# A change to a kernel

A Trainium2 kernel in raw Bass. Each change is traced through the code before it is run; then its result is given, and at the end why.

## The inputs

From the reference program:

~~~python
kernel_name = 'mk_seq_preln_d2_jaxref_r8_099da6'
~~~

The reference program's inputs, by name, type and shape:

~~~text
L0_attn_u: float32 [1, 2048, 128]
L0_attn_W_in: float32 [1064, 128]
L0_attn_conv_w: float32 [288, 1, 4]
L0_attn_conv_b: float32 [288]
L0_attn_dt_bias: float32 [8]
L0_attn_A_log: float32 [8]
L0_attn_D_param: float32 [8]
L0_attn_ln_gamma: float32 [256]
L0_attn_ln_beta: float32 [256]
L0_attn_W_gate: float32 [256, 256]
L0_attn_b_gate: float32 [256]
L0_attn_W_out: float32 [128, 512]
L0_ffn_ln1_w: float32 [128]
L0_ffn_ln1_b: float32 [128]
L0_ffn_ln2_w: float32 [128]
L0_ffn_ln2_b: float32 [128]
L0_ffn_Wqkv: float32 [128, 384]
L0_ffn_bqkv: float32 [384]
L0_ffn_Wo: float32 [128, 128]
L0_ffn_bo: float32 [128]
L0_ffn_gate_W: float32 [128, 8]
L0_ffn_fc1_w: float32 [8, 512, 128]
L0_ffn_fc1_b: float32 [8, 512]
L0_ffn_fc2_w: float32 [8, 128, 512]
L0_ffn_fc2_b: float32 [8, 128]
L1_attn_in_proj_w: float32 [128, 512]
L1_attn_in_proj_b: float32 [512]
L1_attn_conv_w: float32 [256, 1, 4]
L1_attn_conv_b: float32 [256]
L1_attn_x_proj_w: float32 [256, 288]
L1_attn_x_proj_b: float32 [288]
L1_attn_dt_proj_w: float32 [16, 256]
L1_attn_dt_proj_b: float32 [256]
L1_attn_D: float32 [256]
L1_attn_out_proj_w: float32 [256, 128]
L1_attn_out_proj_b: float32 [128]
L1_ffn_w1_w: float32 [512, 128]
L1_ffn_w1_s: float32 [512]
L1_ffn_w2_w: float32 [512, 128]
L1_ffn_w2_s: float32 [512]
L1_ffn_h1_w: float32 [512, 512]
L1_ffn_h1_s: float32 [512]
L1_ffn_h2_w: float32 [512, 512]
L1_ffn_h2_s: float32 [512]
L1_ffn_w3_w: float32 [128, 512]
L1_ffn_w3_s: float32 [128]
~~~

## The kernel

This version passes the check below. Parts that the changes do not touch are left out, as marked.

~~~python
from contextlib import ExitStack
import concourse.bass as bass
from concourse import mybir
F32 = mybir.dt.float32
F32R = mybir.dt.float32r
BF16 = mybir.dt.bfloat16
ALU = mybir.AluOpType
ACT = mybir.ActivationFunctionType
AX = mybir.AxisListType
P = 128
T = 2048
D = 128
BLK = 512
NB = T // BLK
TPB = BLK // P
NT = T // P
EPS = 1e-5
NEG = -1e30
H0, HD0, NS0, CONV = 8, 32, 16, 4
DI = 256
HA, HDA = 16, 8
NE, FF = 8, 512
FC = FF // P
# ... lines 24 to 29 left out
CS_SLOTS = 3
# ... lines 31 to 55 left out
    def wait(self, n=None):
        self.eng.wait_ge(self.sem, self.n if n is None else n)
class Fillings:
    def __init__(self, banks, names, emptied):
        self.banks, self.names, self.emptied = banks, names, emptied
        self.at = {name: n for n, name in enumerate(names)}
    def bank(self, *name):
        return self.banks[self.at[name] % len(self.banks)]
    def take(self, pe, *name):
        n = self.at[name]
        if n >= len(self.banks):
            pe.wait_ge(*self.emptied(*self.names[n - len(self.banks)]))
        return self.bank(*name)
def build(nc, a):
# ... lines 70 to 76 left out
    def sb(name, shape, dt, at=None):
        size = 4 if dt in (F32, F32R) else 2
        for s in shape[1:]:
            size *= s
        size = (size + 31) // 32 * 32
        if at is None:
            at = free[0]
            free[0] += size
        t = nc.alloc_sbuf_tensor_at(name, shape, dt, offset=at + BASE)
        t_end[name] = at + size
        return t
    t_end = {}
    BASE = (nc.sbuf_base + 31) // 32 * 32
    with ctx:
        x_tok = sb("x_tok", [P, NT, D], F32)
# ... lines 92 to 106 left out
        inner = sb("inner", [P, NT, D], F32)
# ... lines 108 to 128 left out
        dt, cs, ecs, bdec = ([sb(f"{n}_even", [P, BLK], F32)] for n in ("dt", "cs", "ecs", "bdec"))
        free[0] = max(free[0], KZ[1][2])
        cs_bc = sb("cs_bc", [P, CS_SLOTS, H0, P], F32)
# ... lines 132 to 163 left out
        qk_parts = sb("qk_parts", [P, 2, 3, BLK], BF16)
        blank = sb("blank", [P, 2, BLK], BF16)
        free[0] = max(free[0], A_NEED)
        A_END = free[0]
        wqkv_raw = sb("wqkv_raw", [P, 3, P], F32)
        nx = sb("nx", [P, BLK], F32)
# ... lines 170 to 181 left out
        for bufs, n in ((dt, "dt"), (cs, "cs"), (ecs, "ecs"), (cdec, "cdec"), (bdec, "bdec")):
            bufs.append(sb(f"{n}_odd", [P, BLK], F32))
        qk_f = sb("qk_f", [P, 2, BLK], F32)
# ... lines 185 to 191 stand in the diff
        assert free[0] <= A_END, (free[0], A_END)
        assert free[0] == P_END
        free[0] = W_END + 11776
        mx = sb("mx", [P, 16, 4], F32)
        mneg = sb("mneg", [P, 2, 16], F32)
        mrow = sb("mrow", [4, 2, 2, BLK], BF16)
# ... lines 198 to 273 left out
        bank = [psum[:, i, :] for i in range(8)]
        s_pair = [psum[:, 0:2, :], psum[:, 2:4, :]]
        S = {n: sem(n) for n in """
            ln_var ln_rstd ln_turned ln_xn pj_act pj_dve xT_lo yn_done yg_done sg_done end_act x_mixed xT_hi
# ... lines 278 to 284 stand in the diff
            gate_in1 hid_filled slot_in2 down_done hid_gated slot_in3 ew_split_hi gate_in2 moe_copied
# ... lines 286 to 291 left out
        def C(name, j=0, w=1):
            return cols[:, COL[name] + j:COL[name] + j + w]
        def ln_stats_dve(o, dve, u, src, double=False, wait=True):
# ... lines 295 to 305 left out
        def ln_apply_dve(dve, u, src, dst, which):
# ... lines 307 to 311 left out
            ins.then_inc(S["ln_xn"], 1)
# ... lines 313 to 317 left out
        def ln_pe(pe, u, out):
            pe.wait_ge(S["ln_xn"], u + 1)
# ... lines 320 to 326 left out
        G = NB * TPB
        def mixer_parts(g):
# ... lines 329 to 331 left out
            return [(what, at, n) for what, at, n in parts if 0 <= at < NB and not (what == "front" and at == 0)] \
# ... lines 333 to 339 stand in the diff
                    ("front", 2): [("pj", b, j) for j in PJ_ORDER[2:7]], ("front", 3): [("pj", b, j) for j in PJ_ORDER[7:9]],
# ... lines 341 to 347 stand in the diff
                    else (S["pj_dve"], 2 * b + j - 6)
            return {"x": (S["xT_hi"], b + 1), "yt": (S["yn_done"], 2 * b + j + 1), "yb": (S["yg_done"], 2 * b + j + 1),
                    "gate": (S["sg_done"], 2 * b + j + 1), "out": (S["end_act"], b + 1),
                    "mix": (S["x_mixed"], b + 1), "px": (S["nx_ready"], b + 1), "pq": (S["qk_evac"], 2 * b + 1),
                    "pk": (S["qk_evac"], 2 * b + 2), "pv": (S["v_done"], b + 1)}[kind]
        ring = Fillings(bank[0:3] + bank[5:7], [name for n in range(5) for name in mixer_fills("front", 0, n)] +
# ... lines 354 to 406 left out
        def end_pe(pe, b, part):
# ... lines 408 to 432 left out
            elif part == 4:
# ... lines 434 to 436 left out
                for k in range(4):
                    src = skip[:, b % 3, k, :] if k < 2 else y2[:, k - 2, :]
# ... lines 439 to 446 left out
        def front_act(o, act, b, part):
# ... lines 448 to 461 left out
            elif part == 1:
                act.wait_ge(S["conv_hist"], b + 1)
                for j in (BREP, CREP):
                    act.activation(convin[:, j - BREP, CONV - 1:], pj(j), ACT.Copy).then_inc(S["pj_act"], 1)
            elif part == 2:
                if b >= 1:
                    act.wait_ge(S["dt_done"], b)
                act.activation(dtv[:, :], pj(DTREP), ACT.Identity, bias=C("dt_bias")).then_inc(S["pj_act"], 1)
# ... lines 470 to 480 left out
                act.activation(dta[:, :], dte[:, :], ACT.Ln, bias=one[:, 0:1]).then_inc(S["dt_lnd"], 1)
            elif part == 3:
# ... lines 483 to 488 left out
                for c in range(TPB):
                    cc = slice(c * P, (c + 1) * P)
                    ins = act.activation(eb[:, cc], cs[b % 2][:, cc], ACT.Exp, scale=-1.0, bias=cs[b % 2][:, (c + 1) * P - 1:(c + 1) * P])
                ins.then_inc(S["eb_done"], 1)
                for n, j in enumerate((BREP, CREP)):
                    act.wait_ge(S["conv_done"], 2 * b + n + 1)
# ... lines 495 to 516 stand in the diff
            act.wait_ge(cs_in[g % CS_SLOTS], 16 * (g // CS_SLOTS + 1))
# ... lines 518 to 524 left out
        def chunk_pool(pool, g):
            for half in range(2):
                pool.wait_ge(S["e_done"], 2 * g + half + 1)
# ... lines 528 to 530 left out
        def end_act(act, b, part):
            if part == 1:
                if b >= 1:
                    act.wait_ge(S["y2_done"], b)
                for half in range(2):
                    act.wait_ge(S["yb_filled"], 2 * b + half + 1)
                    act.activation(yg[:, half, :], ring.bank("yb", b, half)[:, :], ACT.Identity,
                                   scale=C("gamma", half), bias=C("beta", half)).then_inc(S["yg_done"], 1)
            elif part == 3:
                for m in range(2):
                    act.wait_ge(S["gate_filled"], 2 * b + m + 1)
                    act.activation(sg[:, m, :], ring.bank("gate", b, m)[:, :], ACT.Sigmoid,
                                   bias=C("b_gate", m)).then_inc(S["sg_done"], 1)
            elif part == 4:
                act.wait_ge(S["dt_lnd"], min(b + 3, NB))
                act.wait_ge(S["out_filled"], 2 * b + 1)
                act.activation(dte[:, :], ring.bank("out", b, 0)[:, :], ACT.Copy).then_inc(S["end_act"], 1)
# ... lines 548 to 550 left out
        def conv0_dve(o, dve, b, taps):
            for k in taps:
                for j in range(2):
# ... lines 554 to 562 left out
                    else:
# ... lines 564 to 569 stand in the diff
            elif part == 2:
# ... lines 571 to 574 left out
            elif part == 3:
# ... lines 576 to 580 left out
                if b >= 2:
                    dve.wait_ge(S["cs_saved"], 16 * (b - 1))
# ... lines 583 to 632 left out
        def chunk_mid_dve(dve, g):
            s = g % 2
            for half in range(2):
                hs = slice(4 * half, 4 * half + 4)
                dve.wait_ge(S["e_causal"], 2 * g + half + 1)
                dve.tensor_tensor(mdec[:, s, hs, :], edec[:, s, hs, :],
                                  turn_b[:, 2 * P:3 * P].unsqueeze(1).broadcast_to([P, 4, P]), ALU.mult).then_inc(S["m_done"], 1)
# ... lines 640 to 653 left out
        def end_early_dve(o, dve, b, part):
            if part != 1:
                return
            for i in range(TPB):
                dve.wait_ge(S["yt_filled"], 2 * b + i // 2 + 1)
                src = ring.bank("yt", b, i // 2)[:, (i % 2) * DI:(i % 2 + 1) * DI]
                o.did(dve.bn_stats(yst[:, i, :], src))
            o.wait()
            for i in range(TPB):
# ... lines 663 to 668 stand in the diff
            for i in range(TPB):
                src = ring.bank("yt", b, i // 2)[:, (i % 2) * DI:(i % 2 + 1) * DI]
                ins = dve.tensor_scalar(yn[:, i, :], src, ymv[:, i, 0:1], ln_rs[:, 0, i:i + 1], ALU.subtract, ALU.mult)
                if i % 2:
                    ins.then_inc(S["yn_done"], 1)
        def end_late_dve(o, dve, b, part):
            if part == 5:
                dve.wait_ge(S["out_filled"], 2 * b + 2)
                xb = x_tok[:, b * TPB:(b + 1) * TPB, :]
# ... lines 678 to 684 stand in the diff
        ITEMS = [(b, grp) for b in range(NB) for grp in range(4)]
# ... lines 686 to 691 left out
        unit_base = [0]
# ... lines 693 to 727 left out
        for s, quarters in enumerate(MX_AT):
            for hh, quarter in enumerate(quarters):
                for item, n in quarter:
                    if n == len(units(item)) - 1:
# ... lines 732 to 798 stand in the diff
                o.wait()
                for i in range(TPB):
                    o.did(dve.bn_aggr(pl_mv[:, i, :], pl_st[:, i, :]))
# ... lines 802 to 808 stand in the diff
                    ins = dve.tensor_scalar(xn[:, i, :], src[:, i, :], pl_mv[:, i, 0:1], pl_rs[:, 1, i:i + 1],
                                            ALU.subtract, ALU.mult)
                ins.then_inc(S["ln_xn"], 1)
                for i in range(TPB):
# ... lines 813 to 819 stand in the diff
                dve.wait_ge(S["v_filled"], b + 1)
                v_out = v9[:, b * TPB * VW:(b + 1) * TPB * VW].rearrange("p (i h e) -> p i h e", i=TPB, e=HDA + 1)[:, :, :, 0:HDA]
                dve.tensor_tensor(v_out, prep_bank("pv", b)[:, :].rearrange("p (i h e) -> p i h e", i=TPB, e=HDA),
# ... lines 823 to 861 stand in the diff
            sp.wait_ge(S["cs_done"], NB)
            sp.wait_ge(S["pj_act"], 5 * NB)
            blank_sp(sp, 0)
            store_sp(sp, 0)
# ... lines 866 to 871 left out
            sp.wait_ge(S["cs_saved"], 16 * 3)
# ... lines 873 to 875 left out
            store_sp(sp, 1)
# ... lines 877 to 887 stand in the diff
            load_k_sp(sp, 2)
            mrow_sp(sp, 4)
            store_sp(sp, 3)
            blank_sp(sp, 3)
            mrow_sp(sp, 5)
            sp.wait_ge(parts_loaded[1], LOADS * 16)
# ... lines 894 to 897 left out
        def plan(name):
            fill_at[name] = len(fills)
            fills.append(name)
# ... lines 901 to 911 left out
        ROUTE_ACT = {2: ("nx", 0), 4: ("ex", 0), 5: ("gT", 0), 6: ("nx", 1), 8: ("ex", 1), 9: ("gT", 1),
# ... lines 913 to 921 stand in the diff
                for hh in range(4):
                    for item, n in MX_AT[s][hh]:
                        plan(("mx", item, n))
                    if (s, hh) in MROW_AT:
                        plan(("mrow", MROW_AT[s, hh]))
                if step == 1 and k >= 1:
                    plan_tail(k - 1)
                if route_at(ROUTE_PE, k, step):
# ... lines 930 to 944 stand in the diff
                    mx_pe(pe, *at)
                else:
                    mrow_pe(pe, *at)
        def early_dve(o, dve, g):
            for kind, *at in EARLY_DVE.get(g, ()):
                if kind == "mx":
                    mx_dve(dve, *at)
                    if at[1] == 15:
                        mneg_dve(o, dve, at[0])
                else:
                    mrow_dve(dve, *at)
        def fill_bank(*name):
            return early.bank(*name) if name in early.at else ring_m[fill_at[name] % 3]
# ... lines 958 to 969 left out
        def take(pe, *name):
            if name in early.at:
                if early.at[name] == 0:
                    pe.wait_ge(S["y_done"], G)
                return early.take(pe, *name)
            n = fill_at[name]
            if n >= 3:
                pe.wait_ge(*emptied(fills[n - 3]))
            return ring_m[n % 3]
        LAST_BANK = {"tok": 0, "back": 1, "att": 2, "route_x": 3, "route_lg": 3, "route_gT": 3}
        def tail_bank(kind, at):
            last = at == (15 if kind == "tok" else NB - 1)
            return bank[LAST_BANK[kind]] if last else fill_bank(kind, at)
        def tail_take(pe, kind, at):
            last = at == (15 if kind == "tok" else NB - 1)
            return bank[LAST_BANK[kind]] if last else take(pe, kind, at)
        def mx_pe(pe, k, n):
            b, h, i, c = units(k)[n]
            if n == 0 and k % 4 == 0:
                pe.wait_ge(parts_loaded[b % 2], LOADS * 16 * (b // 2 + 1))
# ... lines 990 to 996 stand in the diff
            ins.then_inc(S["mx_filled"], 1)
        def mx_dve(dve, k, n):
            b, h, i, c = units(k)[n]
            w = BLK if c < b else (i + 1) * P
            dve.wait_ge(S["mx_filled"], unit_base[k] + n + 1)
            if n == 0 and k >= 1:
                dve.wait_ge(S["mneg_done"], 2 * k)
            dve.tensor_reduce(mx[:, 4 * i + h % 4, c:c + 1], fill_bank("mx", k, n)[:, 0:w], AX.X, ALU.max).then_inc(S["mx_read"], 1)
        def mneg_dve(o, dve, k):
            b = ITEMS[k][0]
            dve.wait_ge(S["mx_read"], unit_base[k + 1])
            if k >= 2:
                dve.wait_ge(S["mrow_filled"], k - 1)
            dve.tensor_reduce(mneg[:, k % 2, :], mx[:, :, 0:b + 1], AX.X, ALU.max).then_inc(S["mneg_done"], 1)
# ... lines 1011 to 1018 left out
        def mrow_dve(dve, k):
# ... lines 1020 to 1022 left out
            src = fill_bank("mrow", k)[0:4, :]
            dve.tensor_copy(mrow[:, k % 2, 0, :], src).then_inc(S["mrow_done"], 1)
            dve.wait_ge(S["mrow_done"], 2 * k + 1)
            dve.tensor_tensor(mrow[:, k % 2, 1, :], src, mrow[:, k % 2, 0, :], ALU.subtract).then_inc(S["mrow_done"], 1)
        def mrow_sp(sp, k):
            b, grp = ITEMS[k]
            sp.wait_ge(S["mrow_done"], 2 * k + 2)
            for hh in range(4):
                h = 4 * grp + hh
                for n in range(2):
                    r = 64 * (h % 2) + M_ROW + n
                    sp.dma_start(qa[r:r + 1, b, h // 2, :], mrow[hh:hh + 1, k % 2, n, :]).then_inc(m_loaded[k % 4], 16)
# ... lines 1035 to 1037 left out
        def scores_pe(pe, k, kp, hh):
# ... lines 1039 to 1043 left out
            for j in range(2):
                kt = 2 * kp + j
# ... lines 1046 to 1052 stand in the diff
            ins.then_inc(S["s_scores"], 1)
        def probs_act(act, k, kp, hh):
# ... lines 1055 to 1060 left out
            _, lo = q_lo(b, 2 * kp)
            act.activation(probs[:, st % 2, hh, :, lo:], s_pair[n % 2][:, :, lo:], ACT.Exp, scale=SCALE).then_inc(S["p_done"], 1)
        def values_pe(pe, k, kp, j):
            b, grp = ITEMS[k]
            st = step_base[k] + kp
            pe.wait_ge(S["p_done"], 4 * st + 4)
            if kp == 0 and j == 0 and k >= 1:
# ... lines 1068 to 1073 stand in the diff
            for hh in range(4):
                at = kt * VW + (4 * grp + hh) * (HDA + 1)
# ... lines 1076 to 1096 left out
        def tail_att_pe(pe, b):
            out = tail_take(pe, "att", b)
            pe.wait_ge(S["back_copied"], b + 1)
            for i in range(TPB):
                tt = slice(i * P, (i + 1) * P)
                ins = pe.matmul(out[:, tt], o_fm[:, tt], wo[:, :], start=True, stop=True)
            ins.then_inc(S["att_filled"], 1)
        def attention_pe(pe):
            for k, (b, grp) in enumerate(ITEMS):
                steps = 2 * (b + 1)
                pe.wait_ge(m_loaded[k % 4], 8 * 16 * (k // 4 + 1))
                for step in range(steps):
# ... lines 1109 to 1118 left out
                    if step == 1 and k >= 1:
                        tail_pe(pe, k - 1)
# ... lines 1121 to 1127 stand in the diff
            act.wait_ge(S["pv_done"], step_base[k + 1])
            if k >= 1:
                act.wait_ge(S["tok_filled"], k)
            act.activation(o_sb[:, :], bank[7][:, :], ACT.Copy).then_inc(S["o_copied"], 1)
        def attention_act(act):
            for k, (b, grp) in enumerate(ITEMS):
                for kp in range(2 * (b + 1)):
                    for hh in range(4):
# ... lines 1136 to 1143 stand in the diff
                        split_weights_act(act, 0)
# ... lines 1145 to 1150 left out
        def tail_tok_dve(dve, k):
# ... lines 1152 to 1158 left out
            dve.reciprocal(rden[:, k % 2, :, :, :], tok[:, :, :, HDA:HDA + 1]).then_inc(S["rden_done"], 1)
# ... lines 1160 to 1172 left out
        def attention_dve(o, dve):
            for k in range(16):
                for step in range(2 * (ITEMS[k][0] + 1)):
                    for hh in range(4):
# ... lines 1177 to 1180 left out
                        if (step_base[k] + step, hh) in MROW_AT:
                            mrow_dve(dve, MROW_AT[step_base[k] + step, hh])
# ... lines 1183 to 1189 stand in the diff
                            route_norm_dve(o, dve, b)
# ... lines 1191 to 1883 left out
        def net_act(act):
            act.wait_ge(S["c_mixed"], NB)
            net_hi_act(act, 0)
            for b in range(NB):
# ... lines 1888 to 1896 left out
                for l, scale in enumerate(("h1_s", "h2_s")):
                    for m in range(HC):
                        act.wait_ge(S["f_filled"], FPB * b + 2 * HC + HC * l + m + 1)
                        act.wait_ge(S["f_split"], 3 * HC * b + HC * l + m + 1)
                        src = net_fill.bank("h1" if l == 0 else "h2", b, m)[:, :]
# ... lines 1902 to 1909 left out
        def net_norm_dve(o, dve, b):
            src = x_tok[:, b * TPB:(b + 1) * TPB, :]
# ... lines 1912 to 1917 left out
        def net_add_dve(dve, b):
            src = x_tok[:, b * TPB:(b + 1) * TPB, :]
# ... lines 1920 to 1953 left out
        def fweights_act(act, c):
            act.wait_ge(fw_in[c % 2], 16 * (c // 2 + 1))
            act.activation(fw[0][:, 4 * c:4 * c + 4, :], fw_raw[:, c % 2, :, :], ACT.Copy).then_inc(S["fw_hi"], 1)
        def fweights_pool(pool, c):
            pool.wait_ge(S["fw_hi"], c + 1)
            lo_part(pool, fw[1][:, 4 * c:4 * c + 4, :], fw_raw[:, c % 2, :, :], fw[0][:, 4 * c:4 * c + 4, :]).then_inc(S["fw_split"], 2)
# ... lines 1960 to 1968 stand in the diff
            sp.dma_start(wo[:, :], a["wo"]).then_inc(S["in_wo"], 16)
            sp.dma_start(bv[:, :], a["bv"].partition_broadcast(P)).then_inc(S["in_wo"], 16)
            sp.dma_start(bo[:, :], a["bo"].partition_broadcast(P)).then_inc(S["in_wo"], 16)
# ... lines 1972 to 1976 left out
            for b in range(NB):
                sp.wait_ge(S["f_added"], b + 1)
                tiles = slice(b * TPB, (b + 1) * TPB)
                sp.dma_start(a["out"].rearrange("b (i p) d -> p (b i) d", p=P)[:, tiles, :], x_tok[:, tiles, :]).then_inc(S["stored"], 16)
            sp.wait_ge(S["stored"], 16 * NB)
        @block.gpsimd
        def _(pool):
# ... lines 1984 to 1994 left out
            o.did(pool.affine_select(out=headmask[:, :, :], in_=headmask[:, :, :], compare_op=ALU.is_ge, fill=0.0, base=0,
                                     pattern=[[-NS0, H0], [0, HD0]], channel_multiplier=1))
            o.wait()
# ... lines 1998 to 2003 stand in the diff
                pool.tensor_tensor(wk[:, k, :], w_raw[:, 0:DI], tap_bc[:, k, :], ALU.mult).then_inc(S["wk_ready"], 1)
            pool.memset(v9[:, :], 1.0).then_inc(S["v_ones"], 1)
            o.did(pool.memset(blank[:, :, :], 1.0))
# ... lines 2007 to 2011 left out
            for n in range(2):
                pool.affine_select(out=blank[:, n, :], in_=blank[:, n, :], compare_op=ALU.is_ge, fill=0.0,
                                   base=M_ROW + 64 * n + 1, pattern=[[0, BLK]], channel_multiplier=-1).then_inc(S["blank_ready"], 1)
            for n in range(1, 5):
                front_pool(o, pool, 0, n)
            for g in range(G_END):
                if g < G:
                    chunk_pool(pool, g)
                for what, b, n in sorted(mixer_parts(g), key=lambda part: part[2] != 0):
# ... lines 2021 to 2031 stand in the diff
            o = Order(act, S["act_order"])
            act.wait_ge(S["in_x"], 32)
            act.activation(a_neg[:, :], C("a_log"), ACT.Exp).then_inc(S["a_ready"], 1)
            for n in range(5):
                front_act(o, act, 0, n)
            for g in range(G_END):
                if g < G:
                    chunk_act(act, g)
                for what, b, n in mixer_parts(g):
# ... lines 2041 to 2047 stand in the diff
            attention_act(act)
# ... lines 2049 to 2052 left out
        def _(dve):
# ... lines 2054 to 2060 left out
            dve.wait_ge(S["in_x"], 32)
# ... lines 2062 to 2064 left out
            for g in range(G_END):
# ... lines 2066 to 2074 left out
                if g < G:
                    chunk_mid_dve(dve, g)
                for what, b, n in mixer_parts(g):
# ... lines 2078 to 2088 stand in the diff
            net_dve(o, dve)
        @block.tensor
        def _(pe):
# ... lines 2092 to 2095 left out
            for g in range(G_END):
                if g < G:
                    chunk_front_pe(pe, g)
                if 1 <= g <= G:
                    chunk_back_pe(pe, g - 1)
                for what, b, n in mixer_parts(g):
# ... lines 2102 to 2115 stand in the diff
            net_pe(pe)
# ... lines 2117 to 2184 left out
~~~

## The check

Each version is built for the chip and then run in the instruction-level simulator with its race detector on. The run must end, and the outputs must be finite and agree with the reference within bounds. A version can fail by a data race, a semaphore race, a deadlock, NaN or inf, wrong values, a read of memory that it has not written, or a refusal by the build. The simulator fills memory that was never written with NaN and refuses most reads of bytes that still belong to an earlier tile. The race detector takes semaphore waits and drains, with what follows from them, as order. Queue order serves between TensorE's matmuls and transposes, except in the row-tile case below; on another engine it does not order a compute instruction's write after an earlier compute instruction's read, whatever the distance. It also counts as data races, when nothing orders them, two engines on one PSUM bank and 32-partition quadrant, reads included; two matmuls from different row tiles of one tiling mode into one bank and quadrant; and two Pool instructions in which different Q7 cores both read or both write the same 16 partitions, the cores being counted from each operand's start partition. A wait on an engine's compute instruction covers its earlier compute instructions. Most reads of SBUF or PSUM bytes last written under another tensor's name are refused, padding included.

## Change 1, to the kernel above

~~~diff
--- before.py
+++ after.py
@@ -185,7 +185,7 @@
         qk_r = sb("qk_r", [P, 2, BLK], F32)
         assert BASE + free[0] <= nc.sbuf_usable_end
         free[0] = I_END
-        kz = sb("kz", [P, 2, NB, HA // 2, BLK], BF16)
+        kz = sb("kz", [P, 2, NB, 2, HA // 4, BLK], BF16)
         qa = sb("qa", [P, NB, HA // 2, BLK], BF16)
         v9 = sb("v9", [P, NT * VW + 32], F32)
         probs = sb("probs", [P, 2, 4, 2, BLK], F32)
@@ -278,7 +278,7 @@
             pj_filled dec_done tok_dve turned m_done xs_ready e_done e_causal y_done state_done
             s_filled yt_filled yb_filled gate_filled out_filled conv_hist dt_done
             dt_lnd cs_done eb_done conv_done y2_done y_var y_rstd cs_saved nx_ready parts_rest
-            parts_mid qk_evac qk_filled v_done v_filled parts_done inner_ready parts_saved v_ones blank_ready
+            parts_mid qk_evac qk_filled v_done v_filled parts_done inner_ready parts_saved v_ones blank_ready blank_saved in_rest
             bo_added mx_read mrow_done on_done back_copied att_done mx_filled mneg_done mrow_filled p_done
             s_scores pv_done o_copied tok_filled back_filled att_filled rden_done gate_in0 nx2_split lg_done
             gT_done gelu_done moe_added nx2_ready lg_filled gates_done gT_filled lgm_done ex8_done ew_split
@@ -333,7 +333,7 @@
                 + prep_parts(g)
         def prep_parts(g):
             b, n = divmod(g - 10, TPB)
-            return [("prep", b, n)] if 0 <= b < NB - 1 else []
+            return [("prep", b, n)] if 0 <= b < NB // 2 else []
         G_END = G + TPB + 2
         def mixer_fills(what, b, n):
             return {("front", 0): [("x", b, 0)], ("front", 1): [("pj", b, j) for j in PJ_ORDER[0:2]],
@@ -341,7 +341,7 @@
                     ("end", 0): [("yt", b, 0), ("yt", b, 1)], ("end", 1): [("yb", b, 0), ("yb", b, 1)],
                     ("end", 3): [("gate", b, 0), ("gate", b, 1)], ("end", 4): [("out", b, 0)],
                     ("end", 5): [("mix", b, 0)], ("prep", 1): [("px", b, 0)],
-                    ("prep", 2): [("pq", b, 0), ("pk", b, 0), ("pv", b, 0)]}.get((what, n), [])
+                    ("prep", 2): [("pq", b, 0), ("pk", b, 0)], ("prep", 3): [("pv", b, 0)]}.get((what, n), [])
         def mixer_emptied(kind, b, j):
             if kind == "pj":
                 return (S["pj_act"], 5 * b + PJ_ACT.index(j) + 1) if j in PJ_ACT else (S["xs_ready"], 4 * b + j + 3) if j <= XB \
@@ -495,22 +495,24 @@
                     act.activation(xs[b % 2][:, j, :], cacc[:, n, :], ACT.Silu, bias=C("conv0_b", j)).then_inc(S["xs_ready"], 1)
                 for j in (XA, XB):
                     act.activation(xs[b % 2][:, j, :], pj(j), ACT.Silu, bias=C("conv0_b", j)).then_inc(S["xs_ready"], 1)
-        cs_rows = nc.dram_tensor("cs_rows", (NB, H0, BLK), F32, kind="Internal").ap()
+        cs_rows = nc.dram_tensor("cs_rows", (NB, TPB, H0, P), F32, kind="Internal").ap()
         cs_in = [sem(f"cs_in{n}") for n in range(CS_SLOTS)]
         def cs_save_sp(sp, b):
             sp.wait_ge(S["cs_done"], b + 1)
-            sp.dma_start(cs_rows[b], cs[b % 2][0:P:NS0, :]).then_inc(S["cs_saved"], 16)
+            sp.dma_start(cs_rows[b].rearrange("c h t -> h c t"), cs[b % 2][0:P:NS0, :].rearrange("h (c t) -> h c t", c=TPB)).then_inc(S["cs_saved"], 16)
         def cs_load_sp(sp, g):
             b, c = divmod(g, TPB)
             sp.wait_ge(S["cs_saved"], 16 * (b + 1))
             if g >= CS_SLOTS:
                 sp.wait_ge(S["e_done"], 2 * (g - CS_SLOTS + 1))
-            sp.dma_start(cs_bc[:, g % CS_SLOTS, :, :], cs_rows[b, :, c * P:(c + 1) * P].partition_broadcast(P)
+            sp.dma_start(cs_bc[:, g % CS_SLOTS, :, :], cs_rows[b, c].partition_broadcast(P)
                          ).then_inc(cs_in[g % CS_SLOTS], 16)
         def mixer_sp(sp):
             for g in range(G):
                 if g % TPB == 0:
                     cs_save_sp(sp, g // TPB)
+                if g == CS_SLOTS:
+                    blank_save_sp(sp)
                 cs_load_sp(sp, g)
         def chunk_act(act, g):
             s = g % 2
@@ -564,6 +566,8 @@
                         ins.then_inc(S["conv_done"], 1)
         def front_early_dve(o, dve, b, part):
             if part == 0:
+                if b == 1:
+                    dve.wait_ge(S["in_rest"], 16)
                 src = x_tok[:, b * TPB:(b + 1) * TPB, :]
                 ln_stats_dve(o, dve, b, src)
                 ln_apply_dve(dve, b, src, xn, 0)
@@ -663,6 +667,8 @@
                 o.did(dve.bn_aggr(ymv[:, i, :], yst[:, i, :]))
             o.wait()
             dve.tensor_scalar(ln_ve[:, 0, :], ymv[:, :, 1], EPS, None, ALU.add).then_inc(S["y_var"], 1)
+            if b == NB - 1:
+                early_dve(o, dve, G)
             dve.wait_ge(S["y_rstd"], b + 1)
             if b >= 1:
                 dve.wait_ge(S["yb_filled"], 2 * b)
@@ -678,7 +684,8 @@
                 dve.tensor_tensor(xb, ring.bank("mix", b, 0)[:, :].rearrange("p (i d) -> p i d", i=TPB), xb,
                                   ALU.add).then_inc(S["x_mixed"], 1)
         SCALE = HDA ** -0.5
-        part_dram = nc.dram_tensor("qk_part_rows", (2, 3, P, T), BF16, kind="Internal").ap()
+        part_dram = nc.dram_tensor("qk_part_rows", (2, NB, 3, 2, HDA, HA // 2, BLK), BF16, kind="Internal").ap()
+        blank_dram = nc.dram_tensor("blank_rows", (2, P, HA // 4 * BLK), BF16, kind="Internal").ap()
         Q_ROWS, K_ROWS = (0, 0, 1, 1, 0, 2), (0, 1, 0, 1, 2, 0)
         M_ROW = len(Q_ROWS) * HDA
         m_loaded = [sem(f"m_loaded{n}") for n in range(4)]
@@ -732,67 +739,71 @@
                         MROW_AT[divmod(4 * s + hh + 3, 4)] = item
         parts_loaded = [sem("parts_loaded_even"), sem("parts_loaded_odd")]
         def prep_bank(kind, b):
-            return fill_bank(kind, b) if b == NB - 1 else ring.bank(kind, b, 0)
+            return fill_bank(kind, b) if b >= LATE else ring.bank(kind, b, 0)
         def prep_take(pe, kind, b):
-            return take(pe, kind, b) if b == NB - 1 else ring.take(pe, kind, b, 0)
-        def prep_pe(pe, b, n):
-            if n == 1:
+            return take(pe, kind, b) if b >= LATE else ring.take(pe, kind, b, 0)
+        PREP_STEP_PE = ((), ("x",), ("q", "k"), ("v",))
+        PREP_STEP_ACT = ((), ("x",), ("q", "k"), ("q_rest", "k_rest"))
+        PREP_STEP_POOL = (("rstd",), ("inner",), ("q", "k"), ("q_rest", "k_rest"))
+        PREP_STEP_DVE = (("stats",), ("apply",), (), ("v",))
+        LATE = NB // 2
+        def prep_pe(pe, b, part):
+            if part == "x":
                 ln_pe(pe, NB + b, prep_take(pe, "px", b))
-            elif n == 2:
+            elif part in ("q", "k"):
                 if b == 0:
                     pe.wait_ge(S["in_wo"], 64)
                 pe.wait_ge(S["nx_ready"], b + 1)
-                for j, kind in enumerate(("pq", "pk")):
-                    out = prep_take(pe, kind, b)
-                    pe.matmul(out[:, :], wqkv_raw[:, j, :], nx[:, :], start=True, stop=True).then_inc(S["qk_filled"], 1)
+                out = prep_take(pe, "p" + part, b)
+                pe.matmul(out[:, :], wqkv_raw[:, "qk".index(part), :], nx[:, :], start=True, stop=True).then_inc(S["qk_filled"], 1)
+            elif part == "v":
                 out = prep_take(pe, "pv", b)
                 for i in range(TPB):
                     tt = slice(i * P, (i + 1) * P)
                     ins = pe.matmul(out[:, tt], nx[:, tt], wqkv_raw[:, 2, :], start=True, stop=True)
                 ins.then_inc(S["v_filled"], 1)
-        def prep_act(act, b, n):
-            if n == 1:
+        def prep_act(act, b, part):
+            j = "qk".index(part[0]) if part != "x" else 0
+            if part == "x":
                 act.wait_ge(S["ln_turned"], NB + b + 1)
                 if b >= 1:
                     act.wait_ge(S["v_filled"], b)
                 act.activation(nx[:, :], prep_bank("px", b)[:, :], ACT.Identity, scale=C("ln1_w"), bias=C("ln1_b")).then_inc(S["nx_ready"], 1)
-            elif n == 2:
-                for j, (kind, bias) in enumerate((("pq", "bq"), ("pk", "bk"))):
-                    act.wait_ge(S["qk_filled"], 2 * b + j + 1)
-                    if b >= 1:
-                        act.wait_ge(S["parts_rest"], 2 * b - 1 + j)
-                        act.wait_ge(S["parts_saved"], 32 * b)
-                    act.activation(qk_parts[:, j, 0, :], prep_bank(kind, b)[:, :], ACT.Identity, bias=C(bias))
-                    act.activation(qk_f[:, j, :], prep_bank(kind, b)[:, :], ACT.Identity, bias=C(bias)).then_inc(S["qk_evac"], 1)
-            elif n == 3:
-                for j in range(2):
-                    act.wait_ge(S["parts_rest"], 2 * b + j + 1)
-                    act.activation(qk_parts[:, j, 1, :], qk_r[:, j, :], ACT.Copy).then_inc(S["parts_mid"], 1)
-        def prep_pool(o, pool, b, n):
-            if n == 0:
+            elif part in ("q", "k"):
+                bias = C("b" + part)
+                act.wait_ge(S["qk_filled"], 2 * b + j + 1)
+                if b >= 1:
+                    act.wait_ge(S["parts_rest"], 2 * b - 1 + j)
+                    act.wait_ge(S["parts_saved"], 96 * b)
+                act.activation(qk_parts[:, j, 0, :], prep_bank("p" + part, b)[:, :], ACT.Identity, bias=bias)
+                act.activation(qk_f[:, j, :], prep_bank("p" + part, b)[:, :], ACT.Identity, bias=bias).then_inc(S["qk_evac"], 1)
+            else:
+                act.wait_ge(S["parts_rest"], 2 * b + j + 1)
+                act.activation(qk_parts[:, j, 1, :], qk_r[:, j, :], ACT.Copy).then_inc(S["parts_mid"], 1)
+        def prep_pool(o, pool, b, part):
+            j = "qk".index(part[0]) if part[0] in "qk" else 0
+            if part == "rstd":
                 pool.wait_ge(S["ln_var"], NB + b + 1)
                 pool.tensor_tensor(pl_rs[:, :, :], pl_ve[:, :, :], mhalf[:, :].rearrange("p (w i) -> p w i", w=2),
                                    ALU.pow).then_inc(S["ln_rstd"], 1)
-            elif n == 1:
+            elif part == "inner":
                 if b == 0:
                     pool.wait_ge(S["in_wo"], 64)
                 pool.wait_ge(S["inner_ready"], b + 1)
                 ib = inner[:, b * TPB:(b + 1) * TPB, :]
                 pool.tensor_tensor(ib, ib, bo[:, :].unsqueeze(1).broadcast_to([P, TPB, D]), ALU.add).then_inc(S["bo_added"], 1)
-            elif n == 2:
-                for j in range(2):
-                    pool.wait_ge(S["qk_evac"], 2 * b + j + 1)
-                    if b >= 1:
-                        pool.wait_ge(S["parts_done"], 2 * b)
-                    pool.tensor_tensor(qk_r[:, j, :], qk_f[:, j, :], qk_parts[:, j, 0, :], ALU.subtract).then_inc(S["parts_rest"], 1)
-            elif n == 3:
-                for j in range(2):
-                    pool.wait_ge(S["parts_mid"], 2 * b + j + 1)
-                    pool.tensor_tensor(qk_parts[:, j, 2, :], qk_r[:, j, :], qk_parts[:, j, 1, :], ALU.subtract).then_inc(S["parts_done"], 1)
-        def prep_dve(o, dve, b, n):
+            elif part in ("q", "k"):
+                pool.wait_ge(S["qk_evac"], 2 * b + j + 1)
+                if b >= 1:
+                    pool.wait_ge(S["parts_done"], 2 * b)
+                pool.tensor_tensor(qk_r[:, j, :], qk_f[:, j, :], qk_parts[:, j, 0, :], ALU.subtract).then_inc(S["parts_rest"], 1)
+            else:
+                pool.wait_ge(S["parts_mid"], 2 * b + j + 1)
+                pool.tensor_tensor(qk_parts[:, j, 2, :], qk_r[:, j, :], qk_parts[:, j, 1, :], ALU.subtract).then_inc(S["parts_done"], 1)
+        def prep_dve(o, dve, b, part):
             u = NB + b
             src = x_tok[:, b * TPB:(b + 1) * TPB, :]
-            if n == 0:
+            if part == "stats":
                 dve.wait_ge(S["x_mixed"], b + 1)
                 for i in range(TPB):
                     o.did(dve.bn_stats(pl_st[:, i, :], src[:, i, :]))
@@ -802,7 +813,7 @@
                 o.wait()
                 o.did(dve.tensor_scalar(pl_ve[:, 1, :], pl_mv[:, :, 1], 1.0 + EPS, EPS * EPS, ALU.mult, ALU.add))
                 dve.tensor_scalar(pl_ve[:, 0, :], pl_mv[:, :, 1], EPS, None, ALU.add).then_inc(S["ln_var"], 1)
-            elif n == 1:
+            elif part == "apply":
                 dve.wait_ge(S["ln_rstd"], u + 1)
                 dve.wait_ge(S["ln_turned"], u)
                 for i in range(TPB):
@@ -813,7 +824,7 @@
                     ins = dve.tensor_scalar(inner[:, b * TPB + i, :], src[:, i, :], pl_mv[:, i, 0:1], pl_rs[:, 0, i:i + 1],
                                             ALU.subtract, ALU.mult)
                 ins.then_inc(S["inner_ready"], 1)
-            elif n == 2:
+            elif part == "v":
                 if b == 0:
                     dve.wait_ge(S["in_wo"], 64)
                     dve.wait_ge(S["v_ones"], 1)
@@ -823,39 +834,41 @@
                                   bv[:, :].rearrange("p (h e) -> p h e", e=HDA).unsqueeze(1).broadcast_to([P, TPB, HA, HDA]),
                                   ALU.add).then_inc(S["v_done"], 1)
         LOADS = 2 * (len(Q_ROWS) + 2 * len(K_ROWS)) + 8
+        def blank_save_sp(sp):
+            sp.wait_ge(S["blank_ready"], 2)
+            for n in range(2):
+                sp.dma_start(blank_dram[n].rearrange("p (r t) -> p r t", t=BLK),
+                             blank[:, n, :].unsqueeze(1).broadcast_to([P, HA // 4, BLK])).then_inc(S["blank_saved"], 16)
         def blank_sp(sp, b):
-            even, odd = (blank[:, n, :].unsqueeze(1).broadcast_to([P, HA // 4, BLK]) for n in range(2))
-            wide = [blank[:, n, :].unsqueeze(1).broadcast_to([P, HA // 2, BLK]) for n in (1, 0)]
+            even, odd = blank_dram[0], blank_dram[1]
             for half in range(2):
-                sp.dma_start(kz[48:128, half, b, 0::2, :], even[48:128]).then_inc(parts_loaded[b % 2], 16)
-                sp.dma_start(kz[0:64, half, b, 1::2, :], odd[0:64]).then_inc(parts_loaded[b % 2], 16)
-                sp.dma_start(kz[112:128, half, b, 1::2, :], odd[112:128]).then_inc(parts_loaded[b % 2], 16)
+                sp.dma_start(kz[48:128, half, b, 0, :, :].rearrange("p r t -> p (r t)"), even[48:128]).then_inc(parts_loaded[b % 2], 16)
+                sp.dma_start(kz[0:64, half, b, 1, :, :].rearrange("p r t -> p (r t)"), odd[0:64]).then_inc(parts_loaded[b % 2], 16)
+                sp.dma_start(kz[112:128, half, b, 1, :, :].rearrange("p r t -> p (r t)"), odd[112:128]).then_inc(parts_loaded[b % 2], 16)
                 r = M_ROW + 64 * half
-                sp.dma_start(qa[r:r + 16, b, :, :], wide[half][r:r + 16]).then_inc(parts_loaded[b % 2], 16)
+                src = (odd, even)[half][r:r + 16].unsqueeze(1).broadcast_to([16, 2, HA // 4 * BLK])
+                sp.dma_start(qa[r:r + 16, b, :, :].rearrange("p (n r) t -> p n (r t)", n=2), src).then_inc(parts_loaded[b % 2], 16)
         def store_sp(sp, b):
-            tt = slice(b * BLK, (b + 1) * BLK)
-            for j in range(2):
+            for j, name in enumerate("qk"):
                 sp.wait_ge(S["parts_done"], 2 * b + j + 1)
-                sp.dma_start(part_dram[j][:, :, tt].rearrange("n p t -> p n t"), qk_parts[:, j, :, :]).then_inc(S["parts_saved"], 16)
+                for n in range(3):
+                    sp.dma_start(part_dram[j, b, n].rearrange("par e pair t -> pair par e t"), qk_parts[:, j, n, :]).then_inc(S["parts_saved"], 16)
         def load_q_sp(sp, b):
-            tt = slice(b * BLK, (b + 1) * BLK)
-            sp.wait_ge(S["parts_saved"], 32 * b + 32)
+            sp.wait_ge(S["parts_saved"], 96 * b + 96)
             for par in range(2):
                 for g, n in enumerate(Q_ROWS):
                     r0 = 64 * par + g * HDA
-                    src = part_dram[0, n].rearrange("(pair par e) t -> par e pair t", par=2, e=HDA)[par][:, :, tt]
-                    sp.dma_start(qa[r0:r0 + HDA, b, :, :], src).then_inc(parts_loaded[b % 2], 16)
+                    sp.dma_start(qa[r0:r0 + HDA, b, :, :], part_dram[0, b, n, par]).then_inc(parts_loaded[b % 2], 16)
         def load_k_sp(sp, b):
-            tt = slice(b * BLK, (b + 1) * BLK)
-            sp.wait_ge(S["parts_saved"], 32 * b + 32)
+            sp.wait_ge(S["parts_saved"], 96 * b + 96)
             for par in range(2):
                 for g, n in enumerate(K_ROWS):
                     r0 = 64 * par + g * HDA
-                    src = part_dram[1, n].rearrange("(half pair par e) t -> par half e pair t", half=2, par=2, e=HDA)[par]
                     for half in range(2):
-                        sp.dma_start(kz[r0:r0 + HDA, half, b, par::2, :], src[half][:, :, tt]).then_inc(parts_loaded[b % 2], 16)
+                        sp.dma_start(kz[r0:r0 + HDA, half, b, par, :, :], part_dram[1, b, n, par, :, 4 * half:4 * half + 4]
+                                     ).then_inc(parts_loaded[b % 2], 16)
         def prep_sp(sp):
-            sp.wait_ge(S["blank_ready"], 2)
+            sp.wait_ge(S["blank_saved"], 32)
             sp.wait_ge(S["xs_ready"], 16)
             sp.wait_ge(S["conv_done"], 8)
             sp.wait_ge(S["pj_filled"], 9 * NB)
@@ -877,11 +890,11 @@
             load_q_sp(sp, 1)
             load_k_sp(sp, 1)
             mrow_sp(sp, 0)
-            store_sp(sp, 2)
             mrow_sp(sp, 1)
             sp.wait_ge(S["x_mixed"], NB)
             blank_sp(sp, 2)
             mrow_sp(sp, 2)
+            store_sp(sp, 2)
             sp.wait_ge(parts_loaded[0], LOADS * 16)
             load_q_sp(sp, 2)
             mrow_sp(sp, 3)
@@ -913,9 +926,11 @@
                      10: ("nx", 2), 12: ("ex", 2), 13: ("gT", 2)}
         def route_at(table, k, step):
             return table.get(LAST_STEPS * (k - 14) + step) if k >= 14 else None
-        PREP_PE = {(0, 1): 1, (1, 0): 2}
-        PREP_ACT = {(0, 1): 1, (1, 0): 2, (1, 1): 3}
-        PREP_DVE = {(0, 0): 1, (1, 0): 2}
+        PREP_PE = {(0, 0): (2, "x"), (0, 1): (2, "q"), (1, 0): (2, "k"), (1, 1): (2, "v"),
+                   (2, 0): (3, "x"), (2, 1): (3, "q"), (3, 0): (3, "k"), (3, 1): (3, "v")}
+        PREP_ACT = {(0, 0): [(2, "x")], (0, 1): [(2, "q")], (1, 0): [(2, "k"), (2, "q_rest")], (1, 1): [(2, "k_rest")],
+                    (2, 0): [(3, "x")], (2, 1): [(3, "q")], (3, 0): [(3, "k"), (3, "q_rest")], (3, 1): [(3, "k_rest")]}
+        PREP_DVE = {(0, 1): (3, "stats"), (1, 0): (3, "apply"), (1, 1): (2, "v"), (3, 1): (3, "v")}
         for k in range(16):
             for step in range(2 * (ITEMS[k][0] + 1)):
                 s = step_base[k] + step
@@ -930,15 +945,16 @@
                     kind, b = route_at(ROUTE_PE, k, step)
                     plan(("route_" + kind, b))
                 if (k, step) in PREP_PE:
-                    for kind in (("px",), ("pq", "pk", "pv"))[PREP_PE[k, step] - 1]:
-                        plan((kind, NB - 1))
-        EARLY_PE = {16: [("mx", 0, n) for n in range(3)], 17: [("mx", 0, n) for n in range(3, 9)],
-                    19: [("mx", 0, n) for n in range(9, 16)], 20: [("mrow", 0)] + [("mx", 1, n) for n in range(4)],
+                    b, part = PREP_PE[k, step]
+                    plan(("p" + part, b))
+        EARLY_PE = {16: [("mx", 0, n) for n in range(6)], 17: [("mx", 0, n) for n in range(6, 10)],
+                    19: [("mx", 0, n) for n in range(10, 16)], 20: [("mrow", 0)] + [("mx", 1, n) for n in range(4)],
                     21: [("mx", 1, n) for n in range(4, 16)] + [("mrow", 1)]}
-        EARLY_DVE = {17: EARLY_PE[16] + EARLY_PE[17], 19: EARLY_PE[19], 20: EARLY_PE[20], 21: EARLY_PE[21]}
+        EARLY_MID = 3
+        EARLY_DVE = {16: EARLY_PE[16][:EARLY_MID], 17: EARLY_PE[16][EARLY_MID:] + EARLY_PE[17], 19: EARLY_PE[19], 20: EARLY_PE[20], 21: EARLY_PE[21]}
         def early_emptied(kind, k, n=0):
             return (S["mx_read"], unit_base[k] + n + 1) if kind == "mx" else (S["mrow_done"], 2 * k + 2)
-        early = Fillings([bank[3], bank[4], bank[7]], [name for g in sorted(EARLY_PE) for name in EARLY_PE[g]], early_emptied)
+        early = Fillings([bank[7], bank[3], bank[4]], [name for g in sorted(EARLY_PE) for name in EARLY_PE[g]], early_emptied)
         def early_pe(pe, g):
             for kind, *at in EARLY_PE.get(g, ()):
                 if kind == "mx":
@@ -990,7 +1006,7 @@
             out = take(pe, "mx", k, n)
             w = BLK if c < b else (i + 1) * P
             last = c == b
-            ins = pe.matmul(out[:, 0:w], qa[:, b, h // 2, i * P:(i + 1) * P], kz[:, h // 8, c, h % 8, 0:w], start=True, stop=not last,
+            ins = pe.matmul(out[:, 0:w], qa[:, b, h // 2, i * P:(i + 1) * P], kz[:, h // 8, c, h % 2, h % 8 // 2, 0:w], start=True, stop=not last,
                             skip_group_check=True)
             if last:
                 ins = pe.matmul(out[:, w - P:w], maskneg[:, :], identb[:, :], start=False, stop=True, skip_group_check=True)
@@ -1046,7 +1062,7 @@
                 own, lo = q_lo(b, kt)
                 out = bank[2 * (n % 2) + j]
                 diag = kt >= TPB * b
-                ins = pe.matmul(out[:, lo:], kz[:, h // 8, kt // TPB, h % 8, kt % TPB * P:(kt % TPB + 1) * P], qa[:, b, h // 2, lo:],
+                ins = pe.matmul(out[:, lo:], kz[:, h // 8, kt // TPB, h % 2, h % 8 // 2, kt % TPB * P:(kt % TPB + 1) * P], qa[:, b, h // 2, lo:],
                                 start=True, stop=not diag, skip_group_check=True)
                 if diag:
                     ins = pe.matmul(out[:, own:own + P], identb[:, :], maskneg[:, :], start=False, stop=True, skip_group_check=True)
@@ -1068,6 +1084,8 @@
                 pe.wait_ge(S["o_copied"], k)
             if kp == 0 and j == 0:
                 pe.wait_ge(S["v_done"], b + 1)
+            if k == 0:
+                pe.wait_ge(S["mrow_done"], 4)
             out = bank[7]
             kt = 2 * kp + j
             own, _ = q_lo(b, kt)
@@ -1121,7 +1139,7 @@
                     if route_at(ROUTE_PE, k, step):
                         route_pe(pe, *route_at(ROUTE_PE, k, step))
                     if (k, step) in PREP_PE:
-                        prep_pe(pe, NB - 1, PREP_PE[k, step])
+                        prep_pe(pe, *PREP_PE[k, step])
             for j in range(2):
                 values_pe(pe, 15, 2 * NB - 1, j)
         def o_copy_act(act, k):
@@ -1136,8 +1154,8 @@
                         probs_act(act, k, kp, hh)
                     if kp == 0 and k >= 1:
                         o_copy_act(act, k - 1)
-                    if (k, kp) in PREP_ACT:
-                        prep_act(act, NB - 1, PREP_ACT[k, kp])
+                    for at in PREP_ACT.get((k, kp), ()):
+                        prep_act(act, *at)
                     if route_at(ROUTE_ACT, k, kp):
                         route_act(act, *route_at(ROUTE_ACT, k, kp))
                     if k == 15 and kp == 2:
@@ -1183,7 +1201,7 @@
                     if step == 1 and k >= 1:
                         tail_dve(dve, k - 1)
                     if (k, step) in PREP_DVE:
-                        prep_dve(o, dve, NB - 1, PREP_DVE[k, step])
+                        prep_dve(o, dve, *PREP_DVE[k, step])
                     if k == 14 and step == 1:
                         dve.wait_ge(S["moe_pool_consts"], 1)
                         for b in (0, 1):
@@ -1960,9 +1978,11 @@
         block = ctx.enter_context(nc.Block())
         @block.sync
         def _(sp):
-            sp.dma_start(x_tok[:, :, :], a["x"].rearrange("b (i p) d -> p (b i) d", p=P)).then_inc(S["in_x"], 16)
+            x_rows = a["x"].rearrange("b (i p) d -> p (b i) d", p=P)
+            sp.dma_start(x_tok[:, 0:TPB, :], x_rows[:, 0:TPB, :]).then_inc(S["in_x"], 16)
             sp.dma_start(cols[:, :], a["cols"]).then_inc(S["in_x"], 16)
             sp.dma_start(w_raw[:, :], a["win"]).then_inc(S["in_win"], 16)
+            sp.dma_start(x_tok[:, TPB:, :], x_rows[:, TPB:, :]).then_inc(S["in_rest"], 16)
             sp.dma_start(tap_bc[:, :, :].rearrange("p k m -> p (k m)"), a["taps"].partition_broadcast(P)).then_inc(S["in_taps"], 16)
             sp.dma_start(wg_raw[:, :, :], a["wgo"].rearrange("p (j m) -> p j m", m=P)).then_inc(S["in_wg"], 16)
             sp.dma_start(wqkv_raw[:, :, :], a["wqkv"].rearrange("p (j m) -> p j m", m=P)).then_inc(S["in_wo"], 16)
@@ -1998,6 +2018,7 @@
             pool.affine_select(out=headmask[:, :, :], in_=headmask[:, :, :], compare_op=ALU.is_ge, fill=0.0, base=NS0 - 1,
                                pattern=[[NS0, H0], [0, HD0]], channel_multiplier=-1).then_inc(S["consts"], 1)
             front_pool(o, pool, 0, 0)
+            pool.wait_ge(S["ln_xn"], 1)
             pool.wait_ge(S["in_win"], 16)
             pool.wait_ge(S["in_taps"], 16)
             for k in range(CONV):
@@ -2021,11 +2042,17 @@
                     if what == "front":
                         front_pool(o, pool, b, n)
                     elif what == "prep":
-                        prep_pool(o, pool, b, n)
+                        for part in PREP_STEP_POOL[n]:
+                            prep_pool(o, pool, b, part)
                     else:
                         end_pool(o, pool, b, n)
-            for n in range(4):
-                prep_pool(o, pool, NB - 1, n)
+            prep_pool(o, pool, 2, "rstd")
+            prep_pool(o, pool, 2, "inner")
+            prep_pool(o, pool, 3, "rstd")
+            prep_pool(o, pool, 2, "q")
+            prep_pool(o, pool, 3, "inner")
+            for b, part in ((2, "k"), (2, "q_rest"), (2, "k_rest"), (3, "q"), (3, "k"), (3, "q_rest"), (3, "k_rest")):
+                prep_pool(o, pool, b, part)
             moe_pool(o, pool)
         @block.scalar
         def _(act):
@@ -2041,7 +2068,8 @@
                     if what == "front":
                         front_act(o, act, b, n)
                     elif what == "prep":
-                        prep_act(act, b, n)
+                        for part in PREP_STEP_ACT[n]:
+                            prep_act(act, b, part)
                     else:
                         end_act(act, b, n)
             act.wait_ge(S["x_mixed"], NB)
@@ -2078,11 +2106,16 @@
                     if what == "front":
                         front_late_dve(o, dve, b, n)
                     elif what == "prep":
-                        prep_dve(o, dve, b, n)
+                        for part in PREP_STEP_DVE[n]:
+                            prep_dve(o, dve, b, part)
                     else:
                         end_late_dve(o, dve, b, n)
-                early_dve(o, dve, g)
-            prep_dve(o, dve, NB - 1, 0)
+                if g > G:
+                    early_dve(o, dve, g)
+                if g == G + 2:
+                    prep_dve(o, dve, 2, "stats")
+                if g == G + 5:
+                    prep_dve(o, dve, 2, "apply")
             attention_dve(o, dve)
             moe_dve(o, dve)
             scan_dve(o, dve)
@@ -2102,14 +2135,15 @@
                     if what == "front":
                         front_pe(pe, b, n)
                     elif what == "prep":
-                        prep_pe(pe, b, n)
+                        for part in PREP_STEP_PE[n]:
+                            prep_pe(pe, b, part)
                     else:
                         end_pe(pe, b, n)
                 early_pe(pe, g)
             pe.wait_ge(S["x_mixed"], NB)
-            pe.wait_ge(S["qk_evac"], 2 * NB - 2)
-            pe.wait_ge(S["v_done"], NB - 1)
-            pe.wait_ge(S["mrow_done"], 4)
+            pe.wait_ge(S["qk_evac"], NB)
+            pe.wait_ge(S["v_done"], NB // 2)
+            pe.wait_ge(S["mx_read"], unit_base[2])
             attention_pe(pe)
             moe_pe(pe)
             scan_pe(pe)
~~~

### Trace

1. Hunks in order.
   - `kz` becomes `[P,2,NB,2,4,BLK]`.
   - New semaphores `blank_saved` and `in_rest`.
   - Mixer prep covers blocks 0 and 1 only, and `pv` moves to n=3.
   - `cs_rows` is laid out per chunk, and `blank_save_sp` runs at g=3.
   - DVE waits `in_rest` at front b=1.
   - `early_dve(G)` sits inside `end_early_dve`.
   - `part_dram` is reshaped and `blank_dram` is new.
   - Prep is split into named parts; stores give 96 per block; `store_sp(2)` moves after `mrow_sp(2)`.
   - New `PREP_PE/ACT/DVE` and early tables; early banks become 7,3,4.
   - Both matmuls index the new `kz`; `values_pe` waits `mrow_done` 4 at k=0.
   - The x load is split, Pool waits `ln_xn` 1, the Pool tail is reordered, and the PE entry waits change.

2. Layout of `kz`. Head h = 8·half + 2·pair + par. Readers use `h // 8`, `h % 2`, `h % 8 // 2`; h=13 gives half 1, par 1, pair 2. `load_k_sp` writes `part_dram[1,b,n,par,:,4*half:4*half+4]`, shape [8,4,512], into `kz[r0:r0+8,half,b,par]`; global pair 6 lands at local 2. This agrees. The bytes per (half, b) stay 8 KiB, so no region shifts.

3. Store. `part_dram[j,b,n]` viewed as `pair par e t` is (8,2,8,512), against `qk_parts[:, j, n, :]` of (128,512). Flat order p = pair·16+par·8+e matches head·8+e, and counts are equal (65536). Strides [512,8],[32768,2],[4096,8],[1,512] merge par with e, leaving three dims. The SBUF side keeps partitions in dim 0. Is a shape mismatch refused? The Trainium skill describes DMAs whose two sides split their dims differently, so the chip accepts it; the builder's own test is not printed. This stays a small risk.

4. Counts. A store is 2·3·16 = 96; waits are `96*b+96` and `96*b`, so full counts only. Loads are 12 + 24 + 8 = 44 = LOADS. Both `blank_dram` halves are written before `blank_saved` 32, and `prep_sp` waits that. The old `wide` order (1,0) equals `(odd, even)`.

5. Start. `in_x` 32 now covers tiles 0..3 and cols. DVE reads tiles 4..7 after `in_rest`; later blocks follow on DVE. SP issues x-rest and taps without waiting, and Pool's `ln_xn` 1 needs from Pool only `consts` and `front_pool(0,0)`, both already issued. SP's wait for `blank_ready` at g=3 needs only Pool's opening. No cycle. `cs_rows[b,c]` is [8,128], matching a `cs_bc` slot.

6. Mixer preps. b=0 runs at g=10..13, b=1 at 14..17. PE, Act, Pool and DVE tables agree on n. `nx` is read by v at n=3 and rewritten after `v_filled` b. The `pv` bank is released by DVE at the same g, before PE needs it at later g.

7. Early fills. At g=16 PE takes names 0..5; names 3..5 wait `mx_read` 1..3. End part 5 with G_END=22 puts end(3,1) at g=17. Would DVE reach reads 0..2? It waits `yt_filled` 7 and 8, made by PE's end part 0 before `early_pe(16)`, then runs the first three reads before `y_rstd` and before any wait on part-1 `yb` of b=3. PE resumes. Names 3..9 are read at the end of DVE's g=17, while PE's g=17 parts precede `early_pe(17)`. The last group has 34 names: index 31 on bank 3, 32 on bank 4, 33 (`mrow` 1) on bank 7.

8. Entry to attention. `mx_read` 32 frees banks 3 and 4; `mrow` 0, index 16 on bank 3, was released by the take of index 19. Bank 7 is written by `values_pe` after `mrow_done` 4. Banks 0,1,2,5,6: the last five mixer fills are one yb, two gates, out and mix of block 3, all implied by `x_mixed` 4. The prep banks of b=1 are covered by `qk_evac` 4 and `v_done` 2. So the two weakened counts fit the shorter mixer preps.

9. LayerNorm scratch. DVE stats(2) at g=18 needs x_mixed 3, made at g=17. Apply(2) at g=21 waits `ln_rstd` 7, which Pool issues after its loop; Pool's g=21 parts precede DVE's apply. Stats(3) at (0,1): writes of `pl_mv` follow `o.wait()`, which covers apply(2)'s reads. Could Pool's rstd(3) overwrite `pl_rs` under apply(2)? It waits `ln_var` 8, a later DVE instruction, which covers them. `pl_ve` is covered by `ln_rstd` 7.

10. Attention preps. PE: x2 (0,0), q2 (0,1), k2 (1,0), v2 (1,1). Pool order rstd2, inner2, rstd3, q2, inner3, k2, q_rest2, k_rest2. Act's q_rest2 at (1,0) needs Pool q2, behind stats(3) of (0,1): reachable. Act's k_rest2 at (1,1) needs k2, behind inner3, behind apply(3) of DVE (1,0), which needs `ln_rstd` 8 and `ln_turned` 7: both earlier. Act q3 at (2,1) needs `parts_saved` 288, thus `store_sp(2)`, thus `mrow_sp(2)`; item 2 cannot begin without that mrow anyway. `store_sp(3)` needs k_rest3 at (3,1), and `mrow_sp(5)` behind it serves item 5. No cycle.

11. Buffer reuse. `qk_f` q3 waits `parts_rest` 5; `qk_r` waits `parts_done` 6; `qk_parts` waits stores 288. Each covers the previous readers. `v9` of block 2 is written in item 1; should an item-7 stationary slice reach kt 8, PE has by then waited later DVE `mx_read` counts, which cover that write.

12. `plan` and `attention_pe` issue preps in the same place, after routes, so ring positions agree. The body of `emptied` for `px`/`pq`/`pk`/`pv` is left out; whether it takes its count from the block is not visible. Printed names carry the block.

13. Forecast: the riskiest new access is PE writing bank 7 while DVE may still read early `mrow` 1; `pe.wait_ge(S["mrow_done"], 4)` at k=0 closes it. What remains is the store's unequal shapes and the unprinted `emptied`. Printed lines show no fault, so a pass is expected.

Verdict before the run: it passes the check (chance of passing: 80 in 100).

### Result

The version passed the check. It also gave the right result on a Trainium2 chip.

## Why change 1 passed

A near version failed with a semaphore race:

~~~text
SemaphoreRace: Activation (I-1272) waits for semaphore $226 in_x >= 32, which can be met by SP (I-193) (incremented it to 16), SP (I-194) (incremented it to 32) and also by SP (I-194) (incremented it to 32), SP (I-196) (incremented it to 48): on hardware the wait may pass after either.
~~~

From that version to this one:

~~~diff
--- before.py
+++ after.py
@@ -279,5 +279,5 @@
             s_filled yt_filled yb_filled gate_filled out_filled conv_hist dt_done
             dt_lnd cs_done eb_done conv_done y2_done y_var y_rstd cs_saved nx_ready parts_rest
-            parts_mid qk_evac qk_filled v_done v_filled parts_done inner_ready parts_saved v_ones blank_ready blank_saved
+            parts_mid qk_evac qk_filled v_done v_filled parts_done inner_ready parts_saved v_ones blank_ready blank_saved in_rest
             bo_added mx_read mrow_done on_done back_copied att_done mx_filled mneg_done mrow_filled p_done
             s_scores pv_done o_copied tok_filled back_filled att_filled rden_done gate_in0 nx2_split lg_done
@@ -568,5 +568,5 @@
             if part == 0:
                 if b == 1:
-                    dve.wait_ge(S["in_x"], 48)
+                    dve.wait_ge(S["in_rest"], 16)
                 src = x_tok[:, b * TPB:(b + 1) * TPB, :]
                 ln_stats_dve(o, dve, b, src)
@@ -1983,5 +1983,5 @@
             sp.dma_start(cols[:, :], a["cols"]).then_inc(S["in_x"], 16)
             sp.dma_start(w_raw[:, :], a["win"]).then_inc(S["in_win"], 16)
-            sp.dma_start(x_tok[:, TPB:, :], x_rows[:, TPB:, :]).then_inc(S["in_x"], 16)
+            sp.dma_start(x_tok[:, TPB:, :], x_rows[:, TPB:, :]).then_inc(S["in_rest"], 16)
             sp.dma_start(tap_bc[:, :, :].rearrange("p k m -> p (k m)"), a["taps"].partition_broadcast(P)).then_inc(S["in_taps"], 16)
             sp.dma_start(wg_raw[:, :, :], a["wgo"].rearrange("p (j m) -> p j m", m=P)).then_inc(S["in_wg"], 16)
~~~

The easiest place to break was the split x load. `act.wait_ge(S["in_x"], 32)` guards `C("a_log")`, and DVE's wait for 32 guards the first block's tiles. Between them they need the loads of `x_tok[:, 0:TPB, :]` and `cols`.

In this version only those two DMAs increment `in_x`, 16 each, so 32 is its final total and means both have landed. The remaining tiles use `.then_inc(S["in_rest"], 16)`, and DVE waits `in_rest` 16 at `b == 1`.

The near version put all three DMAs on `in_x` and waited 48 at `b == 1`. That wait was a full total, but 32 had become an intermediate value. The message says Activation's wait for 32 can be met by I-193 with I-194, and also by I-194 with I-196. SP issues the third DMA without waiting for the first two. I-193, I-194 and I-196 are likely the first tiles, `cols` and the remaining tiles.

The deciding rule is in the message and in the Trainium skill's DMA page: completion is not FIFO, and two in-flight DMAs that share a semaphore can fill each other's count. A wait could then pass before `cols` or the first tiles had fully landed. The near version on a chip: not run.

The trace in hindsight. The forecast was right. Step 5 decided it: `in_x` 32 covers the first tiles and cols, the rest `in_rest`; it did not ask what a shared semaphore would do.

Step 7, "The last group has 34 names": false; all five groups together have 34, the one at g=21 has 13 (12 mx, 1 mrow).

Step 8, "one yb, two gates, out and mix": false on its own schedule. `prep_parts(g)` comes last, so block 1's `pv` follows both yb at g=17; the last five are pv, two gates, out and mix. `v_done` 2 covers that pv.

Steps 7 and 9 lean on the left-out part schedule, step 11 on an unseen slice width, step 12 on the unseen `emptied`. The result settles the doubts about the store's unequal shapes and `emptied`.

To carry over. When one DMA load is split and a third DMA is added while earlier ones may be in flight, check every existing wait on the shared semaphore: its value must still be a total that only one set of DMAs can reach, and that set must hold the needed DMAs.
